# A change to a kernel

A Trainium2 kernel in raw Bass. Each change is traced through the code before it is run; then its result is given, and at the end why.

## The inputs

The reference program's inputs, by name, type and shape:

~~~text
x: float32 [3125, 256]
src: int32 [50000]
dst: int32 [50000]
edge_type_8: int32 [50000]
node_type_4: int32 [3125]
L0_gnn_Wk: float32 [4, 256, 256]
L0_gnn_bk: float32 [4, 256]
L0_gnn_Wq: float32 [4, 256, 256]
L0_gnn_bq: float32 [4, 256]
L0_gnn_Wv: float32 [4, 256, 256]
L0_gnn_bv: float32 [4, 256]
L0_gnn_Wa: float32 [4, 256, 256]
L0_gnn_ba: float32 [4, 256]
L0_gnn_rel_att: float32 [8, 8, 32, 32]
L0_gnn_rel_msg: float32 [8, 8, 32, 32]
L0_gnn_rel_pri: float32 [8, 8]
L0_gnn_skip: float32 [4]
L0_ffn_Wr: float32 [256, 8]
L0_ffn_br: float32 [8]
L0_ffn_ln_g: float32 [8, 256]
L0_ffn_ln_b: float32 [8, 256]
L0_ffn_W1: float32 [8, 256, 1024]
L0_ffn_b1: float32 [8, 1024]
L0_ffn_W2: float32 [8, 1024, 256]
L0_ffn_b2: float32 [8, 256]
L1_gnn_W1: float32 [256, 256]
L1_gnn_b1: float32 [256]
L1_gnn_W2: float32 [256, 256]
L1_gnn_b2: float32 [256]
L1_gnn_W_ih: float32 [768, 256]
L1_gnn_b_ih: float32 [768]
L1_gnn_W_hh: float32 [768, 256]
L1_gnn_b_hh: float32 [768]
L1_ffn_W_gat: float32 [256, 16]
L1_ffn_att_src: float32 [4, 4]
L1_ffn_att_dst: float32 [4, 4]
L1_ffn_b_gat: float32 [16]
L1_ffn_ln_gamma: float32 [16]
L1_ffn_ln_beta: float32 [16]
L1_ffn_W1: float32 [4, 256, 512]
L1_ffn_b1: float32 [4, 512]
L1_ffn_W2: float32 [4, 512, 256]
L1_ffn_b2: float32 [4, 256]
L1_ffn_edge_index: int32 [2, 32768]
~~~

## The kernel

This version passes the check below. Parts that the changes do not touch are left out, as marked.

~~~python
from contextlib import ExitStack, contextmanager
import numpy as np
import concourse.bass as bass
import concourse.mybir as mybir
F32 = mybir.dt.float32
BF16 = mybir.dt.bfloat16
F16 = mybir.dt.float16
I32 = mybir.dt.int32
U16 = mybir.dt.uint16
ALU = mybir.AluOpType
ACT = mybir.ActivationFunctionType
AX = mybir.AxisListType.X
P = 128
# ... lines 14 to 20 left out
HALF = SLOTS // 2
# ... lines 22 to 32 left out
    def __init__(self, eng, sem, base=0):
        self.eng, self.sem, self.base, self.n = eng, sem, base, 0
    def inc(self, ins):
        ins.then_inc(self.sem, 1)
        self.n += 1
    def wait(self):
        self.eng.wait_ge(self.sem, self.base + self.n)
    def step(self, ins):
        self.inc(ins)
        self.wait()
# ... lines 43 to 76 left out
def together(g):
    used = []
    def sem(name):
        used.append(g.nc.alloc_semaphore(name))
        return used[-1]
    with ExitStack() as scope, g.nc.Block() as block:
        g.shared, g.block, g.scope, outer, g.sem = True, block, scope, g.sem, sem
        yield
    g.shared, g.sem = False, outer
# ... lines 86 to 131 left out
    turns = streams * runs
# ... lines 133 to 137 left out
    def sb(name, shape, dt=F32):
        return ctx.enter_context(nc.sbuf_tensor(f"{tag}_{name}", shape, dt))
    t0 = place_at
# ... lines 141 to 144 left out
    total = sb("total", [P, digits])
    incl = sb("incl", [P, digits])
    start = sb("start", [P, lanes, digits])
    part = start[:, 0:streams * banks, :].rearrange("p q d -> p (q d)").rearrange("p (d b) -> p d b", d=digits)
    tiles = (digits - 1) // per_tile if per_tile else 1
# ... lines 150 to 166 left out
    filled = g.sem(f"{tag}_filled")
    padded = g.sem(f"{tag}_padded")
# ... lines 169 to 188 left out
        ch = Chain(dve, dchain)
        dve.memset(fill[:, :], PAD_WORD).then_inc(filled, 1)
        ch.inc(dve.scalar_tensor_tensor(out=mark[:, :], in0=g.ident[:, :], scalar=MARK, in1=g.before_bf[:, :],
                                        op0=ALU.mult, op1=ALU.add))
# ... lines 193 to 254 left out
        ch.step(dve.scalar_tensor_tensor(out=t0[:, :], in0=t1[:, :], scalar=float(out_chunks), in1=t0[:, :],
                                         op0=ALU.mult, op1=ALU.add))
# ... lines 257 to 289 left out
    at = ctx.enter_context(g.nc.sbuf_tensor(f"{tag}_at", [P, SLOTS], I32))
# ... lines 291 to 341 left out
def pack_typed(g, e, src, dst, etype):
    nc = g.nc
    edges = src.shape[0]
    rows, rest = edges // e.raw_chunks, edges % e.raw_chunks
    assert rows < P
    ctx = g.scope
    def sb(name):
        return ctx.enter_context(nc.sbuf_tensor(f"{e.tag}_{name}", [P, e.raw_chunks], I32))
# ... lines 350 to 352 left out
    chain = g.sem(f"{e.tag}_pack")
# ... lines 354 to 357 left out
        for to, of in ((s, src), (d, dst), (t, etype)):
# ... lines 359 to 367 left out
        ch = Chain(dve, chain)
# ... lines 369 to 374 left out
def pack_looped(g, e, edge_index):
    nc = g.nc
    edges = edge_index.shape[1]
    cols = edges // P
    assert cols * P == edges and cols + g.tiles <= e.raw_chunks
    ctx = g.scope
    def sb(name):
        return ctx.enter_context(nc.sbuf_tensor(f"{e.tag}_{name}", [P, e.raw_chunks], I32))
# ... lines 383 to 386 left out
    chain = g.sem(f"{e.tag}_pack")
# ... lines 388 to 391 left out
        for to, k in ((s, 0), (d, 1)):
# ... lines 393 to 405 left out
        ch = Chain(dve, chain)
# ... lines 407 to 411 left out
    e.tag, e.typed, e.raw_chunks, e.edges = tag, typed, raw_chunks, edges
# ... lines 413 to 421 left out
def build(nc, ins, out):
    nodes, dim = ins["x"].shape
    g = Program()
    g.shared = False
    g.nc, g.nodes, g.dim, g.tiles = nc, nodes, dim, cdiv(nodes, P)
    with ExitStack() as ctx:
        g.sb = lambda name, shape, dt=F32: ctx.enter_context(nc.sbuf_tensor(name, shape, dt))
        g.sem = lambda name: ctx.enter_context(nc.semaphore(name))
# ... lines 430 to 435 left out
def edge_memory(g, e, own):
    n = e.chunks
    def sb(name, shape, dt=F32):
        return own.enter_context(g.nc.sbuf_tensor(f"{e.tag}_{name}", shape, dt))
# ... lines 440 to 447 left out
def derive_edges(g, e):
# ... lines 449 to 452 left out
    def sb(name):
        return ctx.enter_context(nc.sbuf_tensor(f"{e.tag}_{name}", [P, n], I32))
    w, before, after, dst, t0 = sb("w"), sb("before"), sb("after"), sb("dsts"), sb("dt0")
# ... lines 456 to 458 left out
    chain = g.sem(f"{e.tag}_derive")
# ... lines 460 to 473 left out
        ch = Chain(dve, chain)
# ... lines 475 to 511 left out
def layernorm(g, tag, src, dst):
    nc = g.nc
    tiles = g.tiles
    ctx = g.scope
    def sb(name, shape):
        return ctx.enter_context(nc.sbuf_tensor(f"{tag}_{name}", shape, F32))
# ... lines 518 to 520 left out
    chain = g.sem(f"{tag}_chain")
    var_ready = g.sem(f"{tag}_var_ready")
    std_ready = g.sem(f"{tag}_std_ready")
    done = g.sem(f"{tag}_done")
# ... lines 525 to 530 left out
        ch = Chain(dve, chain)
# ... lines 532 to 536 left out
        ch.step(dve.scalar_tensor_tensor(out=diff[:, :, :], in0=diff[:, :, :], scalar=0.25,
                                         in1=diff[:, :, :], op0=ALU.mult, op1=ALU.mult))
        ch.step(dve.scalar_tensor_tensor(out=var[:, :, :], in0=var[:, :, :], scalar=1.0 / g.dim,
                                         in1=diff[:, :, :], op0=ALU.mult, op1=ALU.add))
# ... lines 541 to 579 left out
def hgt_project(g, ins, y, type_hot, q, kv_table, spare, since, until):
    nc = g.nc
    tiles = until - since
    types, dim, _ = ins["L0_gnn_Wk"].shape
    rels, heads, dk, _ = ins["L0_gnn_rel_att"].shape
    halves = dim // P
# ... lines 586 to 588 left out
    def sb(name, shape, dt=F32):
        return ctx.enter_context(nc.sbuf_tensor(f"hp{since}_{name}", shape, dt))
    def psum(name, shape):
        return ctx.enter_context(nc.psum_tensor(f"hp{since}_{name}", shape, F32))
    at = types * halves * wide
# ... lines 594 to 614 left out
    steps = 2 * halves * 2
# ... lines 616 to 621 left out
    def _(sp):
# ... lines 623 to 631 left out
        for n, m in enumerate((ins["L0_gnn_rel_att"], ins["L0_gnn_rel_msg"])):
            for h in range(heads):
                at = h % hh * dk
# ... lines 635 to 650 left out
        ch = Chain(dve, s["chain"])
# ... lines 652 to 700 left out
    def _(pe):
        pe.wait_ge(s["rel_ready"], 1)
        def body(t, first):
# ... lines 704 to 712 left out
            for c0, c1 in ((0, 512), (512, wide)):
                pe.matmul(p_qkv[:, c0:c1], hot_t[:, :], bias[:, c0:c1], start=True, stop=False)
                for k in range(types):
                    for h in range(halves):
                        last = k == types - 1 and h == halves - 1
# ... lines 718 to 736 left out
def gather_rows(pool, g, chunks, sources, staged, used, stage_base=0, used_base=0):
    k = len(sources)
    def body(i, first):
        for h in range(2):
# ... lines 741 to 746 left out
            for b in range(h * HALF, (h + 1) * HALF):
                for _, stage, table, slots, gathered in sources:
                    pool.indirect_dma_start(
                        out=slots[:, b, :], out_offset=None, in_=table,
                        in_offset=bass.IndirectOffsetOnAxis(ap=stage[:, b:b + 1], axis=0)).then_inc(gathered[b], 16)
# ... lines 752 to 760 left out
    deep = 4
# ... lines 762 to 794 left out
def hgt_scores(g, e, q, kv_table, att, kept):
# ... lines 796 to 800 left out
    key_rows = ctx.enter_context(nc.sbuf_tensor("hs_key_rows", [P, SLOTS], I32))
# ... lines 802 to 804 left out
    make_hot, turn, copy, find, found, p_rows = dst_rows(g, "hq", e, q, g.dim)
# ... lines 806 to 808 left out
    def _(pool):
        by_key = kv_table.rearrange("n (k d) -> (n k) d", k=2)
        def body(i, first):
            for h in range(2):
                half = slice(h * HALF, (h + 1) * HALF)
# ... lines 814 to 818 left out
                for b in range(h * HALF, (h + 1) * HALF):
                    both = b == SLOTS - 1
                    pool.indirect_dma_start(
                        out=keys[:, b:b + 2, :].rearrange("p k d -> p (k d)") if both else keys[:, b, :],
                        out_offset=None, in_=kv_table if both else by_key,
                        in_offset=bass.IndirectOffsetOnAxis(ap=key_rows[:, b:b + 1], axis=0)).then_inc(got[b], 16)
        led(pool, loops, body)
    @block.vector
    def _(dve):
# ... lines 828 to 842 left out
        def total(c, b):
# ... lines 844 to 868 left out
def segment_softmax(g, e, att, tiny):
# ... lines 870 to 872 left out
    groups = e.chunks // pieces
# ... lines 874 to 876 left out
    def sb(name, shape):
        return ctx.enter_context(nc.sbuf_tensor(f"{tag}_{name}", shape, F32))
# ... lines 879 to 903 left out
    def _(dve):
# ... lines 905 to 913 left out
        ch = Chain(dve, s["chain"])
        ch.inc(dve.tensor_reduce(least_f[:, :], keep_f, AX, ALU.min))
        ch.step(dve.tensor_reduce(least_b[:, :], keep_b, AX, ALU.min))
        turn = [0]
        def scan_pieces(data0, data1, op0, op1, least, neutral, back):
# ... lines 919 to 936 left out
            to = row_init[:, :].rearrange("o (h c) -> o h c", h=heads)
            of = row_scan[:, :].rearrange("o (h c) -> o h c", h=heads)
# ... lines 939 to 1008 left out
def hgt_sum(g, e, kv_table, att, kept, sums, degree):
# ... lines 1010 to 1014 left out
    def sb(name, shape, dt=F32):
        return ctx.enter_context(nc.sbuf_tensor(f"ha_{name}", shape, dt))
# ... lines 1017 to 1023 left out
    summed, added, begun = g.sem("ha_summed"), g.sem("ha_added"), g.sem("ha_begun")
# ... lines 1025 to 1028 left out
    def _(pool):
        by_value = kv_table.rearrange("n (k d) -> (n k) d", k=2)
        def body(i, first):
            for h in range(2):
                half = slice(h * HALF, (h + 1) * HALF)
# ... lines 1034 to 1038 left out
                for b in range(h * HALF, min((h + 1) * HALF, SLOTS - 1)):
                    pool.indirect_dma_start(
                        out=values[:, b, :], out_offset=None, in_=by_value,
                        in_offset=bass.IndirectOffsetOnAxis(ap=value_rows[:, b:b + 1], axis=0)).then_inc(got[b], 16)
        led(pool, n // SLOTS, body)
    @block.vector
    def _(dve):
# ... lines 1046 to 1049 left out
        def add_batch(c, at_slot, first):
            at = load_tiles(g, mybir.EngineType.DVE, e, c)
            for b in range(HALF):
# ... lines 1053 to 1055 left out
                to = sums[:, bass.ds(at[b], 1), :]
                dve.tensor_tensor(to, to, p_sum[:, at_slot + b:at_slot + b + 1, 0:wide], ALU.add).then_inc(added, 1)
        def body(i, first):
            for h in range(2):
# ... lines 1060 to 1066 left out
                for b in range(h * HALF, (h + 1) * HALF):
                    if b < SLOTS - 1:
                        dve.wait_ge(got[b], i * 16 + 16)
                    of = values[:, b, :] if b < SLOTS - 1 else kept[:, bass.ds(i, 1), :].rearrange("p o d -> p (o d)")
# ... lines 1071 to 1097 left out
def hgt_update(g, ins, sums, y, type_hot, nodes_x):
    nc = g.nc
    types, dim, _ = ins["L0_gnn_Wa"].shape
    halves = dim // P
    tiles = g.tiles
    ctx = g.scope
    def sb(name, shape, dt=F32):
        return ctx.enter_context(nc.sbuf_tensor(f"hu_{name}", shape, dt))
# ... lines 1106 to 1140 left out
    def _(dve):
        ch = Chain(dve, s["chain"])
# ... lines 1143 to 1152 left out
        done = 0
        for t in range(tiles):
# ... lines 1155 to 1159 left out
            dve.wait_ge(s["step"], done)
            dve.tensor_tensor(row, p_bias[:, t % 2, 0:dim], row, ALU.add).then_inc(s["step"], 1)
            done += 1
            for k in range(types):
                dve.wait_ge(s["step"], done)
# ... lines 1165 to 1199 left out
    halves = g.dim // P
    pairs = cdiv(g.tiles, 2)
    deep = 4
# ... lines 1203 to 1233 left out
    halves = g.dim // P
    n = weight.shape[1]
    pairs = cdiv(g.tiles, 2)
    deep = 4
    ctx = g.scope
    def sb(name, shape):
        return ctx.enter_context(nc.sbuf_tensor(f"{tag}_{name}", shape, F32))
# ... lines 1241 to 1325 left out
def top2_routes(g, tag, scores, picks, shares):
# ... lines 1327 to 1330 left out
    def sb(name, width=n):
        return ctx.enter_context(nc.sbuf_tensor(f"{tag}_{name}", [P, g.tiles, width], F32))
    rest, is_top = sb("rest"), sb("is_top")
    top, which = [sb("top0", 1), sb("top1", 1)], sb("which", 1)
    gap, ratio = sb("gap", 1), sb("ratio", 1)
    chain, gap_ready, ratio_ready = g.sem(f"{tag}_chain"), g.sem(f"{tag}_gap"), g.sem(f"{tag}_ratio")
    block = g.block
    @block.vector
    def _(dve):
        ch = Chain(dve, chain)
        count = g.count_f[:, 0:n].unsqueeze(1).to_broadcast(shape)
        of = scores
        for k in range(2):
# ... lines 1344 to 1351 left out
            if k == 0:
                ch.step(dve.scalar_tensor_tensor(out=rest[:, :, :], in0=picks[:, 0, :, :], scalar=-BIG,
                                                 in1=scores[:, :, :], op0=ALU.mult, op1=ALU.add))
                of = rest
# ... lines 1356 to 1368 left out
def place_tokens(g, tag, picks, places, owners, y, slots):
    nc = g.nc
    n = picks.shape[3]
    turns = 2 * g.tiles
    chunks = owners.shape[1]
    ctx = g.scope
    def sb(name, shape, dt=F32):
        return ctx.enter_context(nc.sbuf_tensor(f"{tag}_{name}", shape, dt))
    hot = sb("hot", [P, turns, n], BF16)
    total, incl, goes_on = sb("total", [P, n, turns]), sb("incl", [P, n, turns]), sb("goes_on", [P, n, turns])
# ... lines 1379 to 1384 left out
    hot_made, counted, chain = g.sem(f"{tag}_hot_made"), g.sem(f"{tag}_counted"), g.sem(f"{tag}_chain")
# ... lines 1386 to 1391 left out
        ch = Chain(dve, chain)
# ... lines 1393 to 1426 left out
    def _(pool):
        pool.wait_ge(placed, 1)
        for j in range(turns):
            pool.indirect_dma_start(out=slots, out_offset=bass.IndirectOffsetOnAxis(ap=places[:, j:j + 1], axis=0),
                                    in_=y[:, j % g.tiles, :], in_offset=None).then_inc(moved, 16)
# ... lines 1432 to 1435 left out
    count, dim, hidden = w1.shape
    halves, parts = dim // P, hidden // P
    subs = CHUNK // P
    chunks = owners.shape[1]
    deep = 3
    ctx = g.scope
    def sb(name, shape):
        return ctx.enter_context(nc.sbuf_tensor(f"{tag}_{name}", shape, F32))
# ... lines 1444 to 1583 left out
def gather_mixed(g, tag, made, places, shares, nodes_x, clear=None):
    ctx = g.scope
    turns = 2 * g.tiles
    deep = 8
# ... lines 1588 to 1593 left out
    def _(pool):
        for i in range(turns):
# ... lines 1596 to 1598 left out
            pool.indirect_dma_start(
                out=got_rows[:, i % deep, :], out_offset=None, in_=made,
                in_offset=bass.IndirectOffsetOnAxis(ap=places[:, j:j + 1], axis=0)).then_inc(got[i % deep], 16)
# ... lines 1602 to 1619 left out
    e.tag, e.raw_chunks, e.edges = "cell", of.raw_chunks, of.edges
# ... lines 1621 to 1637 left out
        ch.step(ch.eng.scalar_tensor_tensor(out=t0[:, :], in0=t0[:, :], scalar=float(e.per_dst), in1=t1[:, :],
                                            op0=ALU.mult, op1=ALU.add))
# ... lines 1640 to 1645 left out
def derive_cells(g, e, room):
# ... lines 1647 to 1649 left out
    w, src_tile, group, dst, t0, far = (flat[:, 2 * k * n:2 * (k + 1) * n].bitcast(I32 if k < 5 else F32) for k in range(6))
    loaded, chain = g.sem("cell_loaded"), g.sem("cell_derive")
# ... lines 1652 to 1658 left out
        ch = Chain(dve, chain)
# ... lines 1660 to 1668 left out
        ch.step(dve.scalar_tensor_tensor(out=src_tile[:, :], in0=group[:, :], scalar=-float(CELL_TILES),
                                         in1=src_tile[:, :], op0=ALU.mult, op1=ALU.add))
        ch.step(dve.scalar_tensor_tensor(out=e.at[:, :, :].rearrange("p k j -> p j k"),
                                         in0=src_tile[:, :].rearrange("p (j k) -> p j k", k=2), scalar=float(P),
                                         in1=far[:, :].rearrange("p (j k) -> p j k", k=2), op0=ALU.mult, op1=ALU.add))
        ch.step(dve.tensor_scalar(dst[:, :], dst[:, :], 7, None, ALU.logical_shift_right))
        ch.step(dve.scalar_tensor_tensor(out=t0[:, :], in0=dst[:, :], scalar=float(e.per_dst), in1=group[:, :],
                                         op0=ALU.mult, op1=ALU.add))
# ... lines 1677 to 1680 left out
def sum_cells(g, e, acc, spare):
# ... lines 1682 to 1684 left out
    deep, banks = 3, 4
    lead = deep - 1
    ctx = g.scope
    def sb(name, shape, dt=F16):
        return ctx.enter_context(nc.sbuf_tensor(f"ce_{name}", shape, dt))
# ... lines 1690 to 1693 left out
    part = sb("part", [P, 2, wide], U16)
# ... lines 1695 to 1698 left out
    summed, taken, added = g.sem("ce_summed"), g.sem("ce_taken"), g.sem("ce_added")
# ... lines 1700 to 1704 left out
    def _(dve):
# ... lines 1706 to 1716 left out
        for j in range(pairs):
            if j + lead < pairs:
                if j:
                    dve.wait_ge(summed, j)
                make_hot(j + lead)
            if j % HALF == 0:
                to = nc.values_load_multi_w_load_instructions(
# ... lines 1724 to 1729 left out
            dve.tensor_tensor(cells, cells, part[:, j % 2:j % 2 + 1, :], ALU.add).then_inc(added, 1)
    @block.scalar
    def _(act):
        for j in range(pairs):
            act.wait_ge(summed, j + 1)
            if j >= 2:
                act.wait_ge(added, j - 1)
            act.copy(part[:, j % 2, :], p_cell[:, j % banks, 0:wide]).then_inc(taken, 1)
    @block.tensor
    def _(pe):
        for j in range(pairs):
# ... lines 1741 to 1748 left out
            mm.then_inc(summed, 1)
@phase
def save_nodes(g, nodes_x, to):
# ... lines 1752 to 1754 left out
    def _(sp):
        sp.dma_start(to.rearrange("(t p) d -> p t d", p=P), nodes_x[:, :, :]).then_inc(saved, 16)
# ... lines 1757 to 1765 left out
        for k, (since, until) in enumerate(((0, cdiv(g.tiles, 2)), (cdiv(g.tiles, 2), g.tiles))):
# ... lines 1767 to 1775 left out
    step = 5
# ... lines 1777 to 1786 left out
def gated_graph(g, ins, e, sent, degree, degree_row, state, steps, nodes_x, x_saved, row_tables, *beside):
    nc = g.nc
    counts = e.counts
    dim, halves, tiles = g.dim, g.dim // P, g.tiles
    spans, at = [], 0
    while at < tiles:
        spans.append((at, 2 if (tiles - at) % 3 and tiles - at <= 4 else 3))
        at += spans[-1][1]
    groups = len(spans)
    wide = 3 * P
    late = tiles - spans[-1][1]
    outs = 3 * halves
    turns = steps * groups
    deep = 1
    mats = ((ins["L1_gnn_W1"], 1), (ins["L1_gnn_W2"], 1), (ins["L1_gnn_W_ih"], 3), (ins["L1_gnn_W_hh"], 3))
    blocks = sum(m for _, m in mats) * halves
    W1, W2, WI, WH = 0, dim, 2 * dim, 5 * dim
    per_round = 4
# ... lines 1805 to 1811 stand in the diff
    w = sb("w", [P, halves, blocks * P])
    b1, b2 = sb("b1", [P, halves]), sb("b2", [P, halves])
    least = sb("least", [P, dim])
    per_edge = sb("per_edge", [P, outs])
    into = sb("into", [P, tiles * P], U16)
    b_in, b_state = sb("b_in", [P, outs]), sb("b_state", [P, outs])
    b_both = sb("b_both", [P, 2 * halves])
    packed = sb("packed", [P, deep, tiles, P], U16)
    edges = sb("edges", [P, 2, tiles, wide], BF16)
    mains = (nodes_x[:, :, :].bitcast(BF16), sb("main", [P, tiles, 2 * dim], BF16))
# ... lines 1822 to 1832 stand in the diff
    own_i = spare[:, 2 * more * P:2 * more * P + 2 * tiles].bitcast(I32).rearrange("p (k t) -> p k t", k=2)
    own_f = spare[:, 2 * more * P + 2 * tiles:2 * more * P + 4 * tiles].rearrange("p (k t) -> p k t", k=2)
    lane, total, incl = (spare[:, 2 * more * P + k * tiles:2 * more * P + (k + 1) * tiles] for k in range(4, 7))
    gates = sb("gates", [P, 2, 2, wide])
    fresh = gates[:, :, 0, :]
    move, extra = sb("move", [P, 2, wide]), sb("extra", [P, 2, wide])
    p_all = ctx.enter_context(nc.psum_tensor("gg_p_all", [P, 8, 512], F32))
    R, Z, NX, NH, TAIL = 2, 3, 4, 5, 6
    FUSED = 0
    plain = edges[:, 1, :, :].rearrange("p t c -> p (t c)").bitcast(F32)[:, 0:blocks * dim].rearrange("p (o i) -> p o i", i=dim)
    names = ("loaded", "turned", "turn_read", "summed_bias", "spread", "msg_done", "msg_read", "gru_done",
             "summed", "gates_made", "reset", "fresh_made", "chain", "updated", "row_done", "row_read", "split", "kept", "numbered", "listing",
             "ranked", "hot_made", "found", "chosen", "nearest", "rested", "restored",
             "degree_out", "degree_in", "fused", "fused_read", "edge_bias", "biased", "flipped")
# ... lines 1847 to 1852 stand in the diff
    ahead = spans[0][1] + spans[1][1]
    def whole(j):
        return third[:, :] if j == 2 else w[:, j, W2:W2 + dim]
    def part_of(step, t, part):
        if part == 2:
            return tails[step % 2][:, t, :]
        return mains[step % 2][:, t, part * dim:(part + 1) * dim]
    def row_count(turn):
        return turn // groups * tiles + spans[turn % groups][0]
    def cols(turn):
        first, n = spans[turn % groups]
        until = min((first + n) * P, g.nodes)
        return slice(first * P, until), until - first * P
    block = g.block
    @block.sync
    def _(sp):
        at = 0
        for m, n in mats:
            sp.dma_start(plain[:, at:at + n * halves, :], m.rearrange("(o p) i -> p o i", p=P)).then_inc(
                s["loaded"], 16)
            at += n * halves
        with nc.allow_non_contiguous_dma("a number per partition"):
            for to, of in ((b1, ins["L1_gnn_b1"]), (b2, ins["L1_gnn_b2"]), (b_in, ins["L1_gnn_b_ih"]),
                           (b_state, ins["L1_gnn_b_hh"])):
                sp.dma_start(to[:, :], of.rearrange("(o p) -> p o", p=P)).then_inc(s["loaded"], 16)
            sp.dma_start(degree_row.rearrange("(t p) -> p t", p=P), degree[:, :]).then_inc(s["degree_out"], 16)
        sp.dma_start(least[:, :], ins["L1_gnn_b1"].rearrange("(o n) -> o n", o=1).to_broadcast([P, dim])).then_inc(
            s["loaded"], 16)
        sp.wait_ge(s["degree_out"], 16)
        sp.dma_start(into[:, :], degree_row.rearrange("(o n) -> o n", o=1).to_broadcast([P, tiles * P])).then_inc(
            s["degree_in"], 16)
        def load(since, until):
            for n in range(since, min(until, steps * tiles)):
                if n >= deep:
                    sp.wait_ge(s["spread"], n - deep + 1)
                sp.dma_start(packed[:, n % deep, :, :], counts[n % tiles].rearrange("p (t c) -> p t c", c=P)).then_inc(
# ... lines 1889 to 1910 stand in the diff
    @block.tensor
    def _(pe):
        pe.wait_ge(s["listing"], 3)
        pe.matmul(p_all[:, TAIL, 0:tiles], g.before_bf[:, :], flag[:, :], start=True, stop=True).then_inc(
            s["ranked"], 1)
        pe.matmul(p_all[:, TAIL + 1, 0:tiles], g.ones_bf[:, :], flag[:, :], start=True, stop=True).then_inc(
            s["ranked"], 1)
        for t in range(tiles):
            pe.wait_ge(s["hot_made"], t + 1)
            for j in range(more):
                mm = pe.matmul(p_all[:, NX + j, 0:2], listed[:, t % 2, j * P:(j + 1) * P], own_f[:, :, t],
# ... lines 1922 to 1924 left out
        for r in range(rounds):
            if r >= 2:
                pe.wait_ge(s["turn_read"], r - 1)
            for k in range(per_round):
                mm = pe.transpose(p_all[:, r % 2, k * P:(k + 1) * P],
# ... lines 1930 to 1932 left out
        for k in range(halves):
            for c0, c1 in ((0, 512), (512, 3 * dim)):
                for h in range(halves):
                    mm = pe.matmul(p_all[:, FUSED + 2 * k + c0 // 512, 0:c1 - c0],
                                   plain[:, halves + h, k * P:(k + 1) * P], w[:, h, WI + c0:WI + c1],
                                   start=h == 0, stop=h == halves - 1)
        for m in range(outs):
            for h in range(halves):
                mm = pe.matmul(p_all[:, TAIL, m:m + 1], w[:, h, WI + m * P:WI + (m + 1) * P], b2[:, h:h + 1],
# ... lines 1942 to 1944 left out
        for m in range(outs):
            for h in range(halves):
                mm = pe.matmul(p_all[:, TAIL + 1, m:m + 1], w[:, h, WI + m * P:WI + (m + 1) * P], b1[:, h:h + 1],
                               start=h == 0, stop=h == halves - 1)
        mm.then_inc(s["edge_bias"], 1)
        def to_rows(turn):
            first = row_count(turn)
            if turn >= groups:
                pe.wait_ge(s["updated"], halves * (turn - groups + 1))
            for j in range(spans[turn % groups][1]):
                if first + j >= 2:
                    pe.wait_ge(s["row_read"], first + j - 1)
                t = first % tiles + j
                for h in range(halves):
                    mm = pe.matmul(p_all[:, TAIL + (first + j) % 2, 0:dim], state[:, h, t * P:(t + 1) * P],
                                   w[:, h, W1:W1 + dim], start=h == 0, stop=h == halves - 1)
                mm.then_inc(s["row_done"], 1)
        def to_message(turn, half, since, until):
            step = turn // groups
            own, n = cols(turn)
            if since == 0:
                pe.wait_ge(s["spread"], row_count(turn) + spans[turn % groups][1])
                if turn:
# ... lines 1968 to 1985 stand in the diff
            unit = halves * turn + k
            if unit:
                pe.wait_ge(s["summed"], 3 * unit)
                pe.wait_ge(s["reset"], 2 * unit - 1)
            for bank, col in ((NH, WH + 2 * dim), (R, WH), (Z, WH + dim)):
                for h in range(halves):
                    pe.matmul(p_all[:, bank, 0:n], w[:, h, col + k * P:col + (k + 1) * P], state[:, h, own],
                              start=h == 0, stop=bank == NH and h == halves - 1)
        def from_message(turn, k):
            _, n = cols(turn)
            pe.wait_ge(s["msg_read"], halves * (turn + 1))
            for bank, col in ((R, WI), (Z, WI + dim), (NX, WI + 2 * dim)):
                for h in range(halves):
                    mm = pe.matmul(p_all[:, bank, 0:n], w[:, h, col + k * P:col + (k + 1) * P],
                                   message[:, h, 0:n], start=bank == NX and h == 0, stop=h == halves - 1)
# ... lines 2001 to 2004 left out
        for turn in range(turns):
            fresh_step = turn and turn % groups == 0
            until = late if fresh_step else tiles
            to_message(turn, 0, 0, until)
# ... lines 2009 to 2012 left out
            middle = tiles // 2 if fresh_step and has_rows else until
# ... lines 2014 to 2016 left out
            if middle < until:
                to_message(turn, 1, middle, until)
# ... lines 2019 to 2026 left out
    def _(act):
        for r in range(rounds):
            act.wait_ge(s["turned"], r + 1)
            act.copy(w[:, r % 2, r // 2 * per_round * P:(r // 2 + 1) * per_round * P], p_all[:, r % 2, :]).then_inc(
                s["turn_read"], 1)
        act.wait_ge(s["fused"], 1)
        for k in range(halves):
            for c0, c1 in ((0, 512), (512, 3 * dim)):
                act.copy(w[:, k, WI + c0:WI + c1], p_all[:, FUSED + 2 * k + c0 // 512, 0:c1 - c0]).then_inc(
                    s["fused_read"], 1)
        def spread(n):
# ... lines 2038 to 2043 left out
            act.copy(edges[:, turn % 2, :, j * P:(j + 1) * P], packed[:, n % deep, :, :]).then_inc(s["spread"], 1)
        def read_message(turn, half):
            _, n = cols(turn)
            act.wait_ge(s["msg_done"], halves * turn + half + 1)
            if turn:
                act.wait_ge(s["gru_done"], 3 * halves * turn)
            act.copy(message[:, half, 0:n], p_all[:, half, 0:n]).then_inc(s["msg_read"], 1)
        def make_gates(turn, k):
            _, n = cols(turn)
            unit = halves * turn + k
            for i in range(2):
                act.wait_ge(s["summed"], 3 * unit + i + 1)
                act.activation(gates[:, k, i, 0:n], gates[:, k, i, 0:n], ACT.Sigmoid,
                               bias=b_both[:, i * halves + k:i * halves + k + 1]).then_inc(s["gates_made"], 1)
        def make_fresh(turn, k):
            _, n = cols(turn)
            act.wait_ge(s["reset"], 2 * (halves * turn + k) + 2)
            act.activation(fresh[:, k, 0:n], move[:, k, 0:n], ACT.Tanh,
                           bias=b_in[:, 2 * halves + k:2 * halves + k + 1]).then_inc(s["fresh_made"], 1)
        for n in range(ahead):
            spread(n)
        def spread_next(turn, j):
            if turn + 2 < turns and j < spans[(turn + 2) % groups][1]:
                spread(row_count(turn + 2) + j)
        for turn in range(turns):
# ... lines 2069 to 2088 left out
    def _(dve):
        ch = Chain(dve, s["listing"])
        ch.step(dve.tensor_tensor(total[:, :], sent[:, 0, :], sent[:, 1, :], ALU.add))
        ch.inc(dve.tensor_scalar(flag[:, :], total[:, :], float(exact), None, ALU.is_gt))
        dve.wait_ge(s["numbered"], 2)
        ch.step(dve.tensor_copy(own_f[:, :, :], own_i[:, :, :]))
        dve.wait_ge(s["ranked"], 2)
        ch.inc(dve.tensor_copy(lane[:, :], p_all[:, TAIL, 0:tiles]))
        ch.step(dve.tensor_copy(total[:, :], p_all[:, TAIL + 1, 0:tiles]))
        ch.step(dve.tensor_tensor_scan(incl[:, :], g.ones[:, 0:tiles], total[:, :], 0.0, ALU.mult, ALU.add))
        ch.step(dve.tensor_tensor(incl[:, :], incl[:, :], total[:, :], ALU.subtract))
        ch.step(dve.tensor_tensor(lane[:, :], lane[:, :], incl[:, :], ALU.add))
# ... lines 2101 to 2113 stand in the diff
                [P, tiles, more]), op0=ALU.mult, op1=ALU.add).then_inc(s["chosen"], 1)
        dve.wait_ge(s["loaded"], 16 * 9)
        dve.tensor_tensor(b_both[:, :], b_in[:, 0:2 * halves], b_state[:, 0:2 * halves], ALU.add).then_inc(
            s["summed_bias"], 1)
        dve.tensor_scalar(least[:, :], least[:, :], -1.0, None, ALU.mult).then_inc(s["flipped"], 1)
        dve.wait_ge(s["fused"], 1)
        dve.tensor_copy(per_edge[:, :], p_all[:, TAIL, 0:outs]).then_inc(s["flipped"], 1)
        dve.wait_ge(s["edge_bias"], 1)
        dve.wait_ge(s["flipped"], 2)
        dve.tensor_tensor(per_edge[:, :], per_edge[:, :], p_all[:, TAIL + 1, 0:outs], ALU.add).then_inc(s["biased"], 1)
# ... lines 2124 to 2126 left out
        def read_rows(turn):
            first, step = row_count(turn), turn // groups
# ... lines 2129 to 2131 left out
            if first:
                dve.wait_ge(s["split"], 4 * first)
            if turn >= groups:
                dve.wait_ge(s["rested"], min(turn - groups + 2, groups))
            for j in range(n):
                dve.wait_ge(s["row_done"], first + j + 1)
                dve.tensor_tensor(whole(j), p_all[:, TAIL + (first + j) % 2, 0:dim], least[:, :],
                                  ALU.max).then_inc(s["row_read"], 1)
            dve.wait_ge(s["row_read"], first + n)
            for part in range(2):
                for j in range(n):
                    dve.tensor_copy(part_of(step, t0 + j, part), whole(j)).then_inc(s["split"], 1)
                dve.wait_ge(s["split"], 4 * first + (2 * part + 1) * n)
                for j in range(n):
                    dve.tensor_tensor(whole(j) if part == 0 else part_of(step, t0 + j, 2), whole(j),
                                      part_of(step, t0 + j, part), ALU.subtract).then_inc(s["split"], 1)
                if part == 0:
                    dve.wait_ge(s["split"], 4 * first + 2 * n)
        def keep_rest(k):
            t0, n = spans[k]
            own = slice(t0 * P, (t0 + n) * P)
            dve.wait_ge(much_got[k], 16 * more * n)
            dve.wait_ge(s["split"], 4 * row_count(max(k - 2, -1) + groups + 1))
            if k:
                dve.wait_ge(s["rested"], k)
            dve.tensor_copy(near[:, :, 0:n * P], much[:, :, own]).then_inc(s["nearest"], 1)
            dve.wait_ge(s["nearest"], k + 1)
            dve.tensor_tensor(rest[:, :, own], much[:, :, own], near[:, :, 0:n * P], ALU.subtract).then_inc(
                s["rested"], 1)
        def reset(turn, k):
            own, n = cols(turn)
            unit = halves * turn + k
            col = 2 * halves + k
            for i, (bank, to) in enumerate(((R, gates[:, k, 0, 0:n]), (Z, gates[:, k, 1, 0:n]),
                                            (NX, extra[:, k, 0:n]))):
                dve.wait_ge(s["gru_done"], 3 * unit + i + 1)
                dve.scalar_tensor_tensor(out=to, in0=into[:, own],
                                         scalar=per_edge[:, i * halves + k:i * halves + k + 1],
                                         in1=p_all[:, bank, 0:n], op0=ALU.mult, op1=ALU.add).then_inc(s["summed"], 1)
            dve.wait_ge(s["gates_made"], 2 * unit + 1)
            dve.wait_ge(s["summed"], 3 * unit + 3)
            if unit >= 2:
                dve.wait_ge(s["fresh_made"], unit - 1)
            dve.scalar_tensor_tensor(out=move[:, k, 0:n], in0=p_all[:, NH, 0:n], scalar=b_state[:, col:col + 1],
                                     in1=gates[:, k, 0, 0:n], op0=ALU.add, op1=ALU.mult).then_inc(s["reset"], 1)
            dve.wait_ge(s["reset"], 2 * unit + 1)
            dve.tensor_tensor(move[:, k, 0:n], move[:, k, 0:n], extra[:, k, 0:n], ALU.add).then_inc(s["reset"], 1)
        def update(turn, k):
            own, n = cols(turn)
            unit = halves * turn + k
            old, to = state[:, k, own], move[:, k, 0:n]
            dve.wait_ge(s["fresh_made"], unit + 1)
            dve.wait_ge(s["gates_made"], 2 * unit + 2)
            dve.wait_ge(s["gru_done"], 3 * halves * (turn + 1))
            dve.tensor_tensor(to, old, fresh[:, k, 0:n], ALU.subtract).then_inc(s["chain"], 1)
            dve.wait_ge(s["chain"], 2 * unit + 1)
            dve.tensor_tensor(to, to, gates[:, k, 1, 0:n], ALU.mult).then_inc(s["chain"], 1)
            dve.wait_ge(s["chain"], 2 * unit + 2)
            dve.tensor_tensor(old, fresh[:, k, 0:n], to, ALU.add).then_inc(s["updated"], 1)
        for n in range(groups):
            read_rows(n)
        for turn in range(turns):
            if turn < groups:
                keep_rest(turn)
            if turn:
                reset(turn - 1, 1)
                for k in range(halves):
                    update(turn - 1, k)
                if turn <= turns - groups:
                    read_rows(turn - 1 + groups)
            reset(turn, 0)
        reset(turns - 1, 1)
        for k in range(halves):
# ... lines 2205 to 2217 stand in the diff
        pool.iota(own_i[:, 1, :], pattern=[[1, tiles]], base=-pad_at, channel_multiplier=tiles).then_inc(
            s["numbered"], 1)
        pool.wait_ge(s["chosen"], 1)
        for k, (t0, n) in enumerate(spans):
            for t in range(t0, t0 + n):
                for j in range(more):
                    pool.indirect_dma_start(
                        out=much[:, j, t * P:(t + 1) * P], out_offset=None, in_=cell_rows,
                        in_offset=bass.IndirectOffsetOnAxis(ap=cells_of[:, t, j:j + 1], axis=0)).then_inc(
                            much_got[k], 16)
        gather_rows_of(pool, 0)
    for step in range(1, steps):
# ... lines 2230 to 2237 left out
    halves = g.dim // P
    pairs = cdiv(g.tiles, 2)
    deep = 4
# ... lines 2241 to 2263 left out
def gat_tables(g, ins, feats, src_table, to_row):
# ... lines 2265 to 2268 left out
    def sb(name, shape):
        return ctx.enter_context(nc.sbuf_tensor(f"gt_{name}", shape, F32))
# ... lines 2271 to 2273 left out
    loaded, chain, stored = g.sem("gt_loaded"), g.sem("gt_chain"), g.sem("gt_stored")
# ... lines 2275 to 2286 left out
        ch = Chain(dve, chain)
        dve.wait_ge(loaded, 32)
        ch.step(dve.tensor_copy(from_row[:, :, 0:n], feats[:, :, :]))
        for k, to in enumerate((from_row[:, :, n:n + heads], to_row[:, :, :])):
# ... lines 2291 to 2296 left out
def gat_scores(g, e, src_table, to_row, edge_feats, att):
# ... lines 2298 to 2301 left out
    def sb(name, shape, dt=F32):
        return ctx.enter_context(nc.sbuf_tensor(f"gs_{name}", shape, dt))
# ... lines 2304 to 2306 left out
    staged, used, kept, scored = g.sem("gs_staged"), g.sem("gs_used"), g.sem("gs_kept"), g.sem("gs_scored")
    got_from = [g.sem(f"gs_from{b}") for b in range(SLOTS)]
    make_hot, turn, copy, find, found, p_rows = dst_rows(g, "gd", e, to_row, heads)
# ... lines 2310 to 2316 left out
    def _(dve):
        def body(i, first, last):
            for b in range(SLOTS):
# ... lines 2320 to 2327 left out
                if b % HALF == HALF - 1:
                    slots = slice(b + 1 - HALF, b + 1)
                    at = bass.ds(i * SLOTS + (b + 1 - HALF), HALF)
                    dve.tensor_scalar(edge_feats[:, at, :], from_rows[:, slots, 0:n], 1.0, None,
                                      ALU.mult).then_inc(kept, HALF)
# ... lines 2333 to 2337 left out
        dve.wait_ge(kept, e.chunks)
# ... lines 2339 to 2355 left out
def gat_sum(g, e, edge_feats, att, sums):
# ... lines 2357 to 2362 left out
    weighed, hot_made, summed, added = g.sem("gu_weighed"), g.sem("gu_hot_made"), g.sem("gu_summed"), g.sem("gu_added")
    block = g.block
    @block.vector
    def _(dve):
# ... lines 2367 to 2371 left out
        def add_batch(c, h, first):
            at = load_tiles(g, mybir.EngineType.DVE, e, c)
            for b in range(HALF):
                dve.wait_ge(summed, c + (b + 1))
                if not (first and b == 0):
                    dve.wait_ge(added, c + b)
                to = sums[:, bass.ds(at[b], 1), :]
                bank = h * HALF + b
                dve.tensor_tensor(to, to, p_sum[:, bank:bank + 1, 0:n], ALU.add).then_inc(added, 1)
        def body(i, first):
            for h in range(2):
                c = i * SLOTS + h * HALF
                if not first:
                    dve.wait_ge(summed, c - HALF)
# ... lines 2386 to 2392 left out
    def _(pe):
        pe.wait_ge(weighed, 2)
        def body(i, first):
            for b in range(SLOTS):
# ... lines 2397 to 2401 left out
                pe.matmul(p_sum[:, b:b + 1, 0:n], hot[:, b, :], edge_feats[:, bass.ds(c, 1), :],
                          start=True, stop=True).then_inc(summed, 1)
        led(pe, e.chunks // SLOTS, body)
@phase
def gat_router(g, ins, sums, scores):
# ... lines 2407 to 2411 left out
    def sb(name, s):
        return ctx.enter_context(nc.sbuf_tensor(f"gr_{name}", s, F32))
# ... lines 2414 to 2416 left out
    loaded, chain, var_ready, std_ready = (g.sem(f"gr_{k}") for k in ("loaded", "chain", "var", "std_ready"))
# ... lines 2418 to 2425 left out
        ch = Chain(dve, chain)
# ... lines 2427 to 2450 left out
def store_nodes(g, nodes_x, out):
# ... lines 2452 to 2456 left out
    def _(sp):
        sp.dma_start(out[0:whole * P, :].rearrange("(t p) d -> p t d", p=P), nodes_x[:, 0:whole, :]).then_inc(
            stored, 16)
        sp.dma_start(out[whole * P:g.nodes, :], nodes_x[0:g.nodes - whole * P, whole, :]).then_inc(stored, 16)
        sp.wait_ge(stored, 32)
def build_rest(g, ins, out, hgt, gat, cell):
    nc = g.nc
    padded = g.tiles * P
    halves = g.dim // P
    rels, heads = ins["L0_gnn_rel_pri"].shape
    types = ins["L0_gnn_skip"].shape[0]
    def table(name, shape):
        return nc.dram_tensor(name, shape, F32).ap()
# ... lines 2470 to 2472 left out
    x_saved = table("x_saved", [padded, g.dim])
# ... lines 2474 to 2478 left out
    x = g.sb("nodes", node_shape)
    def scoped(own, name, shape):
        return own.enter_context(nc.sbuf_tensor(name, shape, F32))
# ... lines 2482 to 2487 left out
    with ExitStack() as own:
        hgt.words, hgt.place = (own.enter_context(nc.sbuf_tensor(f"hgt_{name}", [P, hgt.raw_chunks], I32))
# ... lines 2490 to 2507 left out
        kept = scoped(own, "kept", [P, hgt.chunks // SLOTS, g.dim])
# ... lines 2509 to 2536 left out
    def routed(own, tag, count, slots, made):
        chunks = route_chunks(g, count)
        return (scoped(own, f"{tag}_picks", [P, 2, g.tiles, count]), scoped(own, f"{tag}_shares", [P, 2, g.tiles]),
                own.enter_context(nc.sbuf_tensor(f"{tag}_places", [P, 2 * g.tiles], I32)),
                own.enter_context(nc.sbuf_tensor(f"{tag}_owners", [1, chunks], I32)),
                slots[0:chunks * CHUNK, :], made[0:chunks * CHUNK, :])
    with ExitStack() as own:
        count = ins["L0_ffn_Wr"].shape[1]
        picks, shares, places, owners, slots, made = routed(own, "e0", count, slots0, made0)
# ... lines 2546 to 2558 left out
        cell.src_lo, cell.at = scoped(own, "cell_src_lo", [P, cell.chunks]), scoped(own, "cell_at", [P, 2, cell.chunks // 2])
        cell.bin = cell.words[0:1, 0:cell.chunks // 2]
        acc = own.enter_context(nc.sbuf_tensor("cell_acc", [P, cell.bins, cell.width], U16))
# ... lines 2562 to 2564 left out
        with together(g):
            sum_cells(g, cell, acc, picks)
            scatter_edges(g, gat, 0, 176)
            save_nodes(g, x, x_saved)
        with together(g):
            rank_edges(g, gat, 1)
            store_cells(g, cell, acc)
            count_sent(g, cell, acc, sent)
            layernorm(g, "ln3", x, x)
    held.close()
    with ExitStack() as own:
        state = scoped(own, "state", [P, halves, padded])
# ... lines 2577 to 2583 stand in the diff
        edge_memory(g, gat, own)
        derive_edges(g, gat)
        count = ins["L1_ffn_W1"].shape[0]
        picks, shares, places, owners, slots, made = routed(own, "e1", count, slots1, made1)
        with ExitStack() as outer:
            y = scoped(outer, "y3", node_shape)
            to_row = scoped(outer, "to_row", [P, g.tiles, gat_heads])
            with ExitStack() as inner:
                feats = scoped(inner, "feats", [P, g.tiles, n_gat])
# ... lines 2593 to 2618 left out
def kernel(**inputs):
# ... lines 2620 to 2625 left out
    for name in _INS:
        a = _np.ascontiguousarray(inputs[name])
        arrays[f"in_{name}_dram"] = a
        ins[name] = nc.dram_tensor(f"in_{name}_dram", a.shape, _mybir.dt.from_np(a.dtype), kind="ExternalInput").ap()
# ... lines 2630 to 2636 left out
~~~

## The check

Each version is built for the chip and then run in the instruction-level simulator with its race detector on. The run must end, and the outputs must be finite and agree with the reference within bounds. A version can fail by a data race, a semaphore race, a deadlock, NaN or inf, wrong values, a read of memory that it has not written, or a refusal by the build. The simulator fills memory that was never written with NaN and refuses most reads of bytes that still belong to an earlier tile. The race detector takes semaphore waits and drains, with what follows from them, as order. Queue order serves between TensorE's matmuls and transposes, except in the row-tile case below; on another engine it does not order a compute instruction's write after an earlier compute instruction's read, whatever the distance. It also counts as data races, when nothing orders them, two engines on one PSUM bank and 32-partition quadrant, reads included; two matmuls from different row tiles of one tiling mode into one bank and quadrant; and two Pool instructions in which different Q7 cores both read or both write the same 16 partitions, the cores being counted from each operand's start partition. A wait on an engine's compute instruction covers its earlier compute instructions. Most reads of SBUF or PSUM bytes last written under another tensor's name are refused, padding included.

## Change 1, to the kernel above

~~~diff
--- before.py
+++ after.py
@@ -1805,7 +1805,8 @@
     rounds = blocks // per_round * halves
     exact, more = 256, 2
     pad_at = tiles * P - 1
-    assert at == tiles and halves == 2 and e.edges // (exact + 1) <= more * P
+    filled = g.nodes - (tiles - 1) * P
+    assert at == tiles and halves == 2 and e.edges // (exact + 1) <= more * P - filled
     ctx = g.scope
     def sb(name, shape, dt=F32):
         return ctx.enter_context(nc.sbuf_tensor(f"gg_{name}", shape, dt))
@@ -1822,11 +1823,12 @@
     tails = [sb(f"tail{b}", [P, tiles, dim], BF16) for b in range(2)]
     third = sb("third", [P, dim])
     flag = sb("flag", [P, tiles], BF16)
+    same = sb("same", [P, 1])
     who, first_cell = sb("who", [P, more], I32), sb("first_cell", [P, more])
     cells_of = sb("cells_of", [P, tiles, more], I32)
     much = sb("much", [P, more, tiles * P], U16)
     near = w[:, 0:more, W2:W2 + dim].bitcast(BF16)
-    much_rows = sb("much_rows", [P, more, 3 * dim], BF16)
+    much_rows = sb("much_rows", [P, 3 * dim], BF16)
     message = sb("message", [P, halves, wide])
     spare = message[:, :, :].rearrange("p h c -> p (h c)")
     listed = spare[:, 0:2 * more * P].rearrange("p (b c) -> p b c", b=2)
@@ -1847,6 +1849,7 @@
     s = {k: g.sem(f"gg_{k}") for k in names}
     got = [g.sem(f"gg_got{b}") for b in range(deep)]
     much_got = [g.sem(f"gg_much_got{k}") for k in range(groups)]
+    patched = [g.sem(f"gg_patched{b}") for b in range(2)]
     rows_got = g.sem("gg_rows_got")
     cell_rows = counts.rearrange("n p (t c) -> (n p t) c", c=P)
     rest = much[:, :, :].bitcast(BF16)
@@ -1889,22 +1892,37 @@
                     got[n % deep], 16)
         def keep_rows(turn):
             step, (t0, n) = turn // groups, spans[turn % groups]
-            to = row_tables[step % 2][t0 * P:(t0 + n) * P, :].rearrange("(t p) d -> p t d", p=P)
+            to, to_main, to_tail = (table[t0 * P:(t0 + n) * P, :].rearrange("(t p) d -> p t d", p=P)
+                                    for table in row_tables[step % 2])
             sp.wait_ge(s["split"], 4 * (row_count(turn) + n))
             sp.dma_start(to[:, :, 0:2 * dim], mains[step % 2][:, t0:t0 + n, :]).then_inc(s["kept"], 16)
             sp.dma_start(to[:, :, 2 * dim:3 * dim], tails[step % 2][:, t0:t0 + n, :]).then_inc(s["kept"], 16)
+            sp.dma_start(to_main, mains[step % 2][:, t0:t0 + n, :]).then_inc(s["kept"], 16)
+            sp.dma_start(to_tail, tails[step % 2][:, t0:t0 + n, :]).then_inc(s["kept"], 16)
+        def patch(turn):
+            own, n = cols(turn)
+            sp.wait_ge(s["spread"], row_count(turn + 1))
+            sp.wait_ge(s["rested"], min(turn, groups - 1) + 1)
+            sp.dma_start(edges[filled:P, turn % 2, tiles - 1, 0:n], rest[filled:P, 1, own]).then_inc(patched[turn % 2], 16)
         load(0, deep)
         for k in range(groups):
             keep_rows(k)
             if k < ahead:
                 load(deep + k, deep + k + 1)
         done = deep + ahead
+        patch(0)
+        patch(1)
         for turn in range(1, turns - groups + 1):
             until = max(done, row_count(turn + 2) + deep)
             load(done, until)
             done = until
+            patch(turn + 1)
             keep_rows(turn - 1 + groups)
-        load(done, steps * tiles)
+        for turn in range(turns - groups + 2, turns):
+            until = row_count(turn + 1) + deep
+            load(done, until)
+            done = until
+            patch(turn)
         sp.wait_ge(s["msg_done"], halves * groups * (steps - 1))
         sp.dma_start(nodes_x[:, :, :], x_saved.rearrange("(t p) d -> p t d", p=P)).then_inc(s["restored"], 16)
         sp.wait_ge(s["restored"], 16)
@@ -1968,18 +1986,18 @@
                     pe.wait_ge(s["msg_read"], halves * (turn - 1) + half + 1)
             pe.wait_ge(s["split"], 4 * (step * tiles + until))
             for t in range(since, until):
+                if t == tiles - 1:
+                    pe.wait_ge(rows_got, 16 * 3 * (step + 1))
+                    pe.wait_ge(patched[turn % 2], 16 * (turn // 2 + 1))
                 for part in range(3):
                     pe.matmul(p_all[:, half, 0:n], part_of(step, t, part)[:, half * P:(half + 1) * P],
                               edges[:, turn % 2, t, 0:n], start=t == 0 and part == 0, stop=False)
             if until < tiles:
                 return
-            pe.wait_ge(rows_got, 16 * more * (step + 1))
-            pe.wait_ge(s["rested"], min(turn, groups - 1) + 1)
-            for j in range(more):
-                for part in range(3):
-                    col = part * dim + half * P
-                    mm = pe.matmul(p_all[:, half, 0:n], much_rows[:, j, col:col + P], rest[:, j, own],
-                                   start=False, stop=j == more - 1 and part == 2)
+            for part in range(3):
+                col = part * dim + half * P
+                mm = pe.matmul(p_all[:, half, 0:n], much_rows[:, col:col + P], rest[:, 0, own], start=False,
+                               stop=part == 2)
             mm.then_inc(s["msg_done"], 1)
         def from_state(turn, k):
             own, n = cols(turn)
@@ -2101,13 +2119,20 @@
         ch.step(dve.scalar_tensor_tensor(out=lane[:, :], in0=lane[:, :], scalar=1.0, in1=flag[:, :], op0=ALU.add,
                                          op1=ALU.mult))
         ch.step(dve.tensor_scalar(lane[:, :], lane[:, :], -1.0, None, ALU.add))
+        ch.step(dve.tensor_scalar(total[:, :], lane[:, :], float(P), float(filled), ALU.is_ge, ALU.mult))
+        ch.step(dve.tensor_tensor(lane[:, :], lane[:, :], total[:, :], ALU.add))
         for t in range(tiles):
             if t >= 2:
                 dve.wait_ge(s["found"], t - 1)
             dve.tensor_scalar(listed[:, t % 2, :], g.count_f[:, 0:more * P], lane[:, t:t + 1], None,
                               ALU.is_equal).then_inc(s["hot_made"], 1)
         dve.wait_ge(s["found"], tiles)
-        ch.inc(dve.tensor_scalar(who[:, :], p_all[:, NX:NX + more, 0], float(pad_at), None, ALU.add))
+        last = own_f[:, 0, tiles - 1:tiles]
+        ch.step(dve.scalar_tensor_tensor(out=same[:, :], in0=last, scalar=float(filled - P + 1), in1=last,
+                                         op0=ALU.is_lt, op1=ALU.mult))
+        ch.inc(dve.tensor_scalar(who[:, 0:1], p_all[:, NX:NX + 1, 0], float(pad_at), None, ALU.add))
+        ch.inc(dve.scalar_tensor_tensor(out=who[:, 1:2], in0=p_all[:, NX + 1:NX + 2, 0], scalar=float(pad_at),
+                                        in1=same[:, :], op0=ALU.add, op1=ALU.add))
         ch.step(dve.tensor_scalar(first_cell[:, :], p_all[:, NX:NX + more, 1], float(pad_at), None, ALU.add))
         dve.scalar_tensor_tensor(out=cells_of[:, :, :], in0=g.count_f[:, 0:tiles].unsqueeze(2).to_broadcast(
             [P, tiles, more]), scalar=float(tiles * P), in1=first_cell[:, :].unsqueeze(1).to_broadcast(
@@ -2205,13 +2230,17 @@
             update(turns - 1, k)
         dve.wait_ge(s["updated"], halves * turns)
     def gather_rows_of(pool, step):
-        pool.wait_ge(s["kept"], 32 * groups * (step + 1))
+        pool.wait_ge(s["kept"], 64 * groups * (step + 1))
         if step:
             pool.wait_ge(s["msg_done"], halves * groups * step)
-        for j in range(more):
+        table, main_table, tail_table = row_tables[step % 2]
+        for out, of, j in ((mains[step % 2][:, tiles - 1, :], main_table, 1),
+                           (tails[step % 2][:, tiles - 1, :], tail_table, 1),
+                           (much_rows[:, :], table, 0)):
             pool.indirect_dma_start(
-                out=much_rows[:, j, :], out_offset=None, in_=row_tables[step % 2],
-                in_offset=bass.IndirectOffsetOnAxis(ap=who[:, j:j + 1], axis=0)).then_inc(rows_got, 16)
+                out=out, out_offset=None, in_=of,
+                in_offset=bass.IndirectOffsetOnAxis(ap=who[:, j:j + 1], axis=0)).then_inc(
+                    rows_got, 16)
     @block.gpsimd
     def _(pool):
         pool.iota(own_i[:, 0, :], pattern=[[P, tiles]], base=-pad_at, channel_multiplier=1).then_inc(s["numbered"], 1)
@@ -2577,7 +2606,8 @@
         turn_nodes(g, "t1", x, state)
         with together(g):
             gated_graph(g, ins, cell, sent, degree, nc.dram_tensor("degree_row", [padded], U16).ap(), state, 6, x,
-                        x_saved, [nc.dram_tensor(f"row_table{b}", [padded, 3 * g.dim], BF16).ap() for b in range(2)],
+                        x_saved, [[nc.dram_tensor(f"row_table{b}_{n}", [padded, n * g.dim], BF16).ap() for n in (3, 2, 1)]
+                                for b in range(2)],
                         lambda: scatter_edges(g, gat, 1, 0, 96), lambda: scatter_edges(g, gat, 1, 96))
         add_turned(g, "at", state, x)
     with ExitStack() as own:
~~~

### Trace

**Step 1. Hunks in order.**
- Constants: `filled = g.nodes - (tiles - 1) * P`; the assert bound becomes `more * P - filled`.
- Buffers: adds `same` [P,1] F32; `much_rows` loses its `more` axis.
- Semaphores: adds `patched[0..1]`.
- SP: `keep_rows` makes four DMAs; a new `patch(turn)` writes `edges[filled:P, turn % 2, tiles - 1, 0:n]`; the tail load becomes a loop.
- PE: tile `tiles - 1` waits on `rows_got` and `patched`; the extra part uses only `rest[:, 0, own]`.
- DVE: ranks of P and up move by `filled`; `who` column 1 gets `same`.
- Pool: three gathers per step, two into the last tile of `mains` and `tails`; `kept` threshold is 64 per group.
- Caller: three DRAM tables per parity.

**Step 2. Does overwriting all 128 partitions of the last tile destroy real rows?** `own_f[:, 0, tiles-1]` is `P*(tiles-1) - pad_at + p`, which is p - 127. `same` keeps it when p - 127 < filled - 127, so for p < filled, and is 0 otherwise. Column 1 of `who` is PSUM + `pad_at` + `same`. Rank 128 becomes 128 + filled, so output partitions below `filled` match no rank and hold 0. There `who` = tiles\*128 - 1 + p - 127 = (tiles-1)\*128 + p, the row's own index. A real row is gathered back onto itself. Unlisted entries are -1, fail `is_ge` P, and stay -1. The largest moved rank is under 2P by the new assert.

**Step 3. Are the new operands legal and written?** `same` is written by a `ch.step` before `who` reads it. The two-input `who[:, 1:2]` instruction takes one tensor from PSUM and one from SBUF, [P,1] each, with PSUM filled before `wait_ge(s["found"], tiles)`. `total` is rewritten after the stepped subtract and scan that read it. `own_f` lives in `message`, and DVE now reads it, after `wait_ge(s["found"], tiles)`. ACT writes `message` only after `msg_done`; PE reaches that after `rows_got`; Pool gathers only after `chosen`, which follows the read on DVE. The wait on `chosen` closes that. Space shrinks by 1536 bytes for `much_rows` and grows by a few for `same`.

**Step 4. Gather against the DMAs that read the same tile.** `keep_rows` reads `mains` and `tails` into DRAM, 4 x 16 = 64 per turn. Pool waits `64 * groups * (step + 1)`. Could step 1's increments fill step 0's total? Step 1's `split` needs updates of step 0, which need messages, which need `rows_got` of step 0, which Pool raises only after its `kept` wait. So the total is exact, and as the Trainium skill states for DMA completion, only full counts mean landed data; every wait here asks for the full total. `rows_got` waits 48, 96 and so on, with three DMAs per step; step 1's gathers wait `msg_done` of all of step 0. DVE's splits precede `kept`. Rewriting of `mains[0]` at step 2 comes after PE's `row_done`, itself after PE's `rows_got` waits. The restore of `nodes_x` waits for messages of steps 0 to 4, while step 5 uses `mains[1]`.

**Step 5. Patch ordering.** For turn 0, `patch` waits `spread >= row_count(1)`, all tiles of turn 0, and `rested >= 1`. PE waits `patched[0] >= 16`; turn 2 waits 32 and turn 1 waits `patched[1] >= 16`. PE no longer waits `rested` itself, but `rest[:, 0, own]` is read after `patched`, which SP issues after `rested`. Both message halves pass `t == tiles - 1` before the extra part. Is a patch ordered with the next spread into that slot? The waits inside `spread` are left out (lines 2038 to 2043). PE's `msg_done` of that turn carries the patch, so the usual slot-reuse wait would cover it. The patched rows belonged to pad source nodes, and unused lanes multiply by the pad cell's rest, as they did before.

**Step 6. Coverage.** Patches are 0, 1, then 2 to turns-groups+1, then turns-groups+2 to turns-1: each turn once. The last load bound is `steps * tiles + 1`, clipped by `min`, so every count is loaded.

**Step 7. Can SP block in a cycle?** With spans of 3, `ahead` is 6, and loads 0 to 6 precede `patch(0)`. `patch(0)` needs `rested` 1: DVE's `keep_rest(0)` waits only gathers and step 0's splits. `patch(1)` needs `rested` 2, so DVE must finish `reset(0, 0)`, which needs `gates_made` 1 from ACT. Load 7 now stands behind `patch(1)`. ACT's `spread_next(0, 1)` needs load 7. So a cycle arises exactly if ACT runs `spread_next(0, 1)` before `make_gates(0, 0)`. The same form recurs: `patch(turn + 1)` needs `reset(turn, 0)` during the first group round, while spread index `row_count(turn+2) + 1` is loaded after it. ACT's loop order is in left-out lines 2069 to 2088. Load 6 is already issued, so `spread_next(0, 0)` is safe before or after `make_gates(0, 0)`.
For later turns the old code already put `keep_rows(turn - 1 + groups)` ahead of that load, which waits DVE's `read_rows` just before `reset(turn, 0)`. The new demand is thus only slightly later. The printed lines leave this open without showing a cycle.

**Step 8. Step boundary.** PE at turn `groups` needs `rows_got` 96, so `kept` for turn 2\*groups-1, issued by SP in iteration `groups` after `patch(groups + 1)`. That patch needs spreads of turn groups+1, which ACT makes for slot reuse after messages of turn groups-1, and `rested` = groups, reached at DVE turn groups-1. Neither needs the message of turn `groups`, so no cycle. In the tail loop `rested` is long met and loads run one tile beyond each patch's spreads.

**Step 9. Accumulation.** Start stays on `t == 0 and part == 0` and stop on the last extra part of `rest[:, 0]`. Each listed node appears once, either in `much_rows` or in the last tile, whose main and tail parts come from the same split values. The sum is unchanged apart from order.

**Step 10. Weighing.** No race, wrong index or unwritten read follows from the printed lines. The riskiest new access is the gather over the live last tile, closed by `pool.wait_ge(s["kept"], 64 * groups * (step + 1))` and by `same`. The remaining risk is a deadlock through SP's `patch` standing before the next load, dependent on unseen ACT order. The forecast is a pass.

Verdict before the run: it passes the check (chance of passing: 75 in 100).

### Result

The version passed the check. It also gave the right result on a Trainium2 chip.

## Why change 1 passed

A near version failed with a semaphore race:

~~~text
SemaphoreRace: PE (I-23633) waits for semaphore $122 gg_patched >= 160, which can be met by SP (I-20835) (incremented it to 160) and also by SP (I-20849) (incremented it to 176): on hardware the wait may pass after either.
~~~

From that version to this one:

~~~diff
--- before.py
+++ after.py
@@ -1844,5 +1844,5 @@
     plain = edges[:, 1, :, :].rearrange("p t c -> p (t c)").bitcast(F32)[:, 0:blocks * dim].rearrange("p (o i) -> p o i", i=dim)
     names = ("loaded", "turned", "turn_read", "summed_bias", "spread", "msg_done", "msg_read", "gru_done",
-             "summed", "gates_made", "reset", "fresh_made", "chain", "updated", "row_done", "row_read", "split", "kept", "patched", "numbered", "listing",
+             "summed", "gates_made", "reset", "fresh_made", "chain", "updated", "row_done", "row_read", "split", "kept", "numbered", "listing",
              "ranked", "hot_made", "found", "chosen", "nearest", "rested", "restored",
              "degree_out", "degree_in", "fused", "fused_read", "edge_bias", "biased", "flipped")
@@ -1850,4 +1850,5 @@
     got = [g.sem(f"gg_got{b}") for b in range(deep)]
     much_got = [g.sem(f"gg_much_got{k}") for k in range(groups)]
+    patched = [g.sem(f"gg_patched{b}") for b in range(2)]
     rows_got = g.sem("gg_rows_got")
     cell_rows = counts.rearrange("n p (t c) -> (n p t) c", c=P)
@@ -1903,5 +1904,5 @@
             sp.wait_ge(s["spread"], row_count(turn + 1))
             sp.wait_ge(s["rested"], min(turn, groups - 1) + 1)
-            sp.dma_start(edges[filled:P, turn % 2, tiles - 1, 0:n], rest[filled:P, 1, own]).then_inc(s["patched"], 16)
+            sp.dma_start(edges[filled:P, turn % 2, tiles - 1, 0:n], rest[filled:P, 1, own]).then_inc(patched[turn % 2], 16)
         load(0, deep)
         for k in range(groups):
@@ -1988,5 +1989,5 @@
                 if t == tiles - 1:
                     pe.wait_ge(rows_got, 16 * 3 * (step + 1))
-                    pe.wait_ge(s["patched"], 16 * (turn + 1))
+                    pe.wait_ge(patched[turn % 2], 16 * (turn // 2 + 1))
                 for part in range(3):
                     pe.matmul(p_all[:, half, 0:n], part_of(step, t, part)[:, half * P:(half + 1) * P],
~~~

The easiest place to break is the completion count of `patch`. Adjacent patches can be in flight together: `patch(10)` waits for the spreads of turn 10 and for `rested`, and neither says that `patch(9)` has landed.

The near version counted both on one semaphore. PE's wait for turn 9, `16 * (turn + 1)` = 160, could be met by the increment to 160 or by the later one to 176, and the message names exactly those two values. The Trainium skill gives the rule: DMA engines finish independently, so when two DMAs in flight share a semaphore, one's early completions can fill the other's count.

Here `patched[turn % 2]` gives neighbours different semaphores, and `16 * (turn // 2 + 1)` is 80 for turn 9. The next increment of that semaphore is turn 11's. `patch(11)` first waits `s["spread"]` for all of turn 11, whose spreads overwrite the `edges` slot of turn 9. Those spreads likely wait for turn 9's `msg_done`, which PE raises after its `patched` wait. The waits in `spread` are left out, but the clean race-detector run agrees with this chain.

The overwritten last tile stays right because `same` makes each real row gather itself, after `pool.wait_ge(s["kept"], 64 * groups * (step + 1))`.

The trace in hindsight. Steps 2, 4 and 5 carried the forecast: the self-gather of real rows, the exact `kept` total and the patch order. Step 5 quoted the right values, 16 and 32, but did not ask whether another patch's increment could meet PE's wait, so the risk shown by the near version was closed only indirectly, through slot reuse. Step 5 rested on the left-out waits in `spread`; steps 7 and 8 rested on ACT's left-out order and on slot reuse. The result settles step 7's open doubt for this build: SP's `patch` standing ahead of the next load makes no cycle. It also settles step 5's doubt about the next spread into a patched slot, as far as the race detector sees.

To carry over. When a change adds a DMA per turn that is counted on a semaphore, check whether the next turn's DMA is ordered neither behind the consumer's wait nor behind the increments that wait counts. If it is behind neither, and the wait does not ask for the full total of both, the two need separate semaphores or an added wait between them, and the reuse of each semaphore must be ordered behind that wait or behind the increments it counts.
